# A change to a kernel

A Trainium2 kernel in raw Bass. Each change is traced through the code before it is run; then its result is given, and at the end why.

## The inputs

From the reference program:

~~~python
kernel_name = 'mk_flamingo_gated_d2_seqx_r4_0006f3'
~~~

The reference program's inputs, by name, type and shape:

~~~text
x: float32 [16, 256, 512]
ctx_2048: float32 [16, 256, 512]
g_xattn: float32 [2]
g_ffn: float32 [2]
L0_xattn_w: float32 [512]
L0_xattn_u: float32 [512]
L0_ffn_gate_w: float32 [8, 512]
L0_ffn_w_gate: float32 [8, 256, 512]
L0_ffn_w_up: float32 [8, 256, 512]
L0_ffn_w_down: float32 [8, 512, 256]
L0_ffn_sh_gate: float32 [512, 512]
L0_ffn_sh_up: float32 [512, 512]
L0_ffn_sh_down: float32 [512, 512]
L0_ffn_se_gate_w: float32 [1, 512]
L1_ffn_gate_w: float32 [64, 512]
L1_ffn_w_gate: float32 [64, 512, 352]
L1_ffn_w_up: float32 [64, 512, 352]
L1_ffn_w_down: float32 [64, 352, 512]
L1_ffn_sw_gate: float32 [512, 704]
L1_ffn_sw_up: float32 [512, 704]
L1_ffn_sw_down: float32 [704, 512]
~~~

## The kernel

This version passes the check below. Parts that the changes do not touch are left out, as marked.

~~~python
import numpy as np
import concourse.bass as bass
from concourse import mybir
from contextlib import ExitStack
F32 = mybir.dt.float32
BF16 = mybir.dt.bfloat16
F32R = mybir.dt.float32r
I32 = mybir.dt.int32
U32 = mybir.dt.uint32
ALU = mybir.AluOpType
ACT = mybir.ActivationFunctionType
AX = mybir.AxisListType
P = 128
B, T, C = 16, 256, 512
N = B * T
# ... lines 16 to 20 left out
E1, H1, S1, K1, CAP = 64, 352, 704, 6, 64
# ... lines 22 to 30 left out
WAYS1, SLOTS1, AHEAD1 = 8, 4, 3
PAIRS1 = E1 // 2
# ... lines 33 to 39 left out
def wait(eng, sem, value):
    if not isinstance(value, int) or value > 0:
        eng.wait_ge(sem, value)
def alone(eng):
    eng.nop(nofuse=True)
class Chain:
    def __init__(self, eng, sem, per_turn):
        self.eng, self.sem, self.per, self.n, self.base = eng, sem, per_turn, 0, 0
# ... lines 48 to 61 left out
        self.first = isinstance(i, int) and i == 0
        self.last = isinstance(i, int) and i == count - 1
        self.third = not isinstance(i, int) or i >= 2
    def before(self):
        wrap = self.s == 0
        return Turn(self.i - 1, self.round - wrap, (self.s - 1) % self.ways, self.count, self.ways)
# ... lines 68 to 70 left out
def first(count, ways=2):
    return Turn(0, 0, 0, count, ways)
def last(count, ways=2):
    return Turn(count - 1, count // ways - 1, ways - 1, count, ways)
# ... lines 75 to 90 left out
class Memory:
    def __init__(self, nc, phase):
        self.nc, self.phase, self.stack = nc, phase, ExitStack()
    def sb(self, name, shape, dt=F32):
        return self.stack.enter_context(self.nc.sbuf_tensor(self.phase + name, shape, dt))
    def ps(self, name, shape=(P, 512), dt=F32):
        return self.stack.enter_context(self.nc.psum_tensor(self.phase + name, list(shape), dt))
    def sem(self, name):
        return self.stack.enter_context(self.nc.semaphore(self.phase + name))
# ... lines 100 to 105 left out
def setup(nc, io, c):
    with Memory(nc, "setup_") as m:
# ... lines 108 to 117 left out
        with nc.Block() as block:
            @block.sync
            def _(sp):
# ... lines 121 to 125 left out
                for d in (io["xn0"], io["xn1"], io["out"]):
                    sp.dma_start(d[N:N + DUMMY, :], zeros[:]).then_inc(stored, 16)
# ... lines 128 to 135 left out
            def _(pool):
                nc.gpsimd.memset(c.ident[:], 0.0).then_inc(made, 1)
# ... lines 138 to 170 left out
            def _(dve):
# ... lines 172 to 174 left out
                nc.vector.tensor_scalar(fill[:, :, 0], slot_low[:], float(N), None, ALU.add).then_inc(dve_s, 1)
                nc.vector.memset(fill[:, :, 1], UNUSED).then_inc(dve_s, 1)
                nc.vector.tensor_copy(c.ident16[:], c.ident[:]).then_inc(dve_s, 1)
                nc.vector.tensor_scalar(c.base0[:], c.expert_no[:, 0:E0], float(N), None, ALU.mult).then_inc(dve_s, 1)
# ... lines 179 to 183 left out
                nc.vector.tensor_scalar(c.gate_half[:], c.gate[:], 0.5, None, ALU.mult).then_inc(dve_s, 1)
                dve.wait_ge(const_s, 64)
                nc.vector.tensor_scalar(c.u_neg[:], c.u[:], -1.0, None, ALU.mult).then_inc(dve_s, 1)
                nc.vector.tensor_scalar(c.gate_neg[:], c.gate[:], -0.5, None, ALU.mult).then_inc(dve_s, 1)
                nc.vector.tensor_scalar(c.gate_quarter[:], c.gate[:], 0.25, None, ALU.mult).then_inc(dve_s, 1)
class Norm:
# ... lines 190 to 208 left out
    def pool(self, nc, pool, b):
# ... lines 210 to 212 left out
        nc.gpsimd.tensor_scalar(self.var[:], self.mv[:, :, 1], EPS, None, ALU.add).then_inc(self.rstd_s, 1)
        nc.gpsimd.tensor_scalar(self.neg[:], self.mv[:, :, 0], -1.0, None, ALU.mult).then_inc(self.rstd_s, 1)
# ... lines 215 to 217 left out
        nc.gpsimd.tensor_tensor(self.shift[:], self.neg[:], self.rstd[:], ALU.mult).then_inc(self.rstd_s, 1)
    def act(self, nc, act, b, out, x):
        act.wait_ge(self.rstd_s, 4 * b.i + 4)
        for j in range(TJ):
            nc.scalar.activation(out[:, j, :], x[:, j, :], ACT.Identity, bias=self.shift[:, j:j + 1],
                                 scale=self.rstd[:, j:j + 1]).then_inc(self.done_s, 1)
# ... lines 224 to 229 left out
        ins = nc.tensor.matmul(out, a[i], b[j], start=start and n == 0, stop=stop and n == 2)
    return ins
def wkv_phase(nc, io, c):
    with Memory(nc, "wkv_") as m:
# ... lines 234 to 245 left out
        sg = [m.sb(f"silu_gate_{s}", [P, T]) for s in range(2)]
        hT = m.sb("hT", [P, M0, T])
# ... lines 248 to 256 left out
        slot = m.sb("slot", [P, TJ, E0])
# ... lines 258 to 260 left out
        pair = [m.sb(f"pair_{s}", [P, TJ, K0, 3], I32) for s in range(2)]
# ... lines 262 to 284 left out
        with nc.Block() as block:
# ... lines 286 to 406 left out
            def _(act):
# ... lines 408 to 423 left out
                def bonus_exp(b, t, u, sign, made):
                    act.wait_ge(wkv_c, WKV_STEPS * b.i + 7)
                    wait(act, y_done, b.i)
                    for k in range(KC):
                        nc.scalar.activation(t[:, k, :], aq[:, k, :], ACT.Relu, bias=u[:, k:k + 1], scale=sign).then_inc(exps, 1)
                    act.wait_ge(exps, EXP_STEPS * b.i + made)
                    nc.scalar.activation(t[:], t[:], ACT.Exp, scale=-1.0).then_inc(exps, 1)
# ... lines 431 to 439 left out
                def gaps(b):
                    act.wait_ge(gap_s, b.i + 1)
                    nc.scalar.activation(tgap[:], gap[:], ACT.Tanh, scale=0.5).then_inc(tgap_s, 1)
                def tanh_gate(b, n):
                    act.wait_ge(gu_s, M0 * b.i + n + 1)
                    nc.scalar.activation(tg[n % 2][:], ffn_ps[n % 2][:, 0:T], ACT.Tanh, scale=0.5).then_inc(tg_s, 1)
# ... lines 446 to 474 left out
            def _(pool):
                def enter(b):
                    pool.wait_ge(exps, EXP_STEPS * b.i + 5)
                    nc.gpsimd.tensor_tensor(e2v[:], e2[:], vT[b.s][:], ALU.mult).then_inc(products, 1)
                def bonus(b):
                    pool.wait_ge(exps, EXP_STEPS * b.i + 10)
                    nc.gpsimd.tensor_tensor(ev[:], em[:], vT[b.s][:], ALU.mult).then_inc(products, 1)
                def quotient(b):
                    pool.wait_ge(wkv_c, WKV_STEPS * b.i + 16)
                    nc.gpsimd.tensor_tensor(aq[:], aq[:], em[:], ALU.add).then_inc(products, 1)
                    pool.wait_ge(wkv_c, WKV_STEPS * b.i + 17)
                    pool.wait_ge(products, 4 * b.i + 2)
                    nc.gpsimd.tensor_tensor(am[:], am[:], ev[:], ALU.add).then_inc(products, 1)
                def scatter(b):
                    pool.wait_ge(pair_s, b.i + 1)
                    alone(pool)
                    for j in range(TJ):
                        for k in range(K0):
                            nc.gpsimd.indirect_dma_start(
                                io["list0"], bass.IndirectOffsetOnAxis(ap=pos[b.s][:, j, k:k + 1], axis=0),
                                pair[b.s][:, j, k, :], None).then_inc(scat[b.s], 16)
# ... lines 496 to 513 left out
            def _(dve):
# ... lines 515 to 541 left out
                def divide(b):
# ... lines 543 to 547 left out
                    v.tensor_tensor(yT[:], am[:], aq[:], ALU.mult).then_inc(y_done, 1)
                def residual(b):
                    wait(dve, x2_out[b.s], 16 * b.round)
                    for j in range(TJ):
                        dve.wait_ge(y_tr, 2 * b.i + j + 1)
                        v.scalar_tensor_tensor(x1[b.s][:, j, :], post_ps[j][:], c.gate[:, 0:1], x[b.s][:, j, :],
                                               ALU.mult, ALU.add).then_inc(x1_s, 1)
# ... lines 555 to 557 left out
                def route(b):
# ... lines 559 to 571 left out
                    v.tensor_tensor(gap[:, :, 0:1], top[:, :, 0:1], top[:, :, 1:2], ALU.subtract).then_inc(gap_s, 1)
# ... lines 573 to 581 left out
                    v.tensor_tensor(chosen[:], hot[:, :, 0, :], hot[:, :, 1, :], ALU.add).then_inc(chosen_s, 1)
                def slots(b):
# ... lines 584 to 596 left out
                    scaled = posts.did(v.tensor_scalar(ssc[:], tgap[:, :, 1], 1.0, c.gate_quarter[:, 2:3], ALU.add, ALU.mult))
# ... lines 598 to 608 left out
                def hidden(b, n):
# ... lines 610 to 616 left out
                    v.tensor_tensor(hT[:, n, :], sg[s][:], ffn_ps[s][:, T:2 * T], ALU.mult).then_inc(freed, 1)
                def shared(b, j):
                    dve.wait_ge(down_s, TJ * b.i + j + 1)
                    v.scalar_tensor_tensor(x1[b.s][:, j, :], ffn_ps[j][:], ssc[:, j:j + 1], x1[b.s][:, j, :],
                                           ALU.mult, ALU.add).then_inc(freed, 1)
                def turn(b):
                    one, two = not b.first and b.before(), b.third and b.before().before()
# ... lines 624 to 671 left out
def routed0_phase(nc, io, c):
    with Memory(nc, "routed0_") as m:
        HW = H0 // P
        wgu = c.wgu0
        wdn = m.sb("wdn", [P, E0, HW, C])
# ... lines 677 to 683 left out
        pair = [m.sb(f"pair_{s}", [P, 3], I32) for s in range(WAYS0)]
        xg = [m.sb(f"xg_{s}", [P, C]) for s in range(SLOTS0)]
        xT = [m.sb(f"xT_{s}", [P, KC, P]) for s in range(2)]
        sg, h = (m.sb(n, [P, H0]) for n in ("silu_gate", "h"))
        hT = [m.sb(f"hT_{z}", [P, H0], F32R) for z in ("high", "low")]
        ys = [m.sb(f"ys_{s}", [P, C]) for s in range(SLOTS0)]
        xt_ps = [m.ps(f"xt_ps{n}") for n in range(2)]
        gu_ps = [m.ps(f"gu_ps{n}") for n in range(2)]
        ht_ps = m.ps("ht_ps")
        y_ps = [m.ps(f"y_ps{n}") for n in range(2)]
        table = m.sem("table_steps")
        pair_in = [m.sem(f"pair_in{s}") for s in range(SLOTS0)]
# ... lines 696 to 698 left out
        silu_s, h_s = m.sem("silu_done"), m.sem("h_done")
        ht_s, ht_ev, y_s, ys_s = m.sem("h_transposed"), m.sem("h_evacuated"), m.sem("y_ready"), m.sem("y_scaled")
        placed = [m.sem(f"rows_placed{s}") for s in range(SLOTS0)]
        with nc.Block() as block:
            def uses(t):
                return t.round * (WAYS0 // SLOTS0) + t.s // SLOTS0 + 1
            @block.sync
            def _(sp):
                for e in range(E0):
                    sp.dma_start(wdn[:, e], io["w_down0"][e].rearrange("(k p) n -> p k n", p=P)).then_inc(c.weights0_in, 16)
                sp.wait_ge(table, TABLE_STEPS0)
                def turn(t):
                    wait(sp, placed[t.s % SLOTS0], 16 * (uses(t) - WAYS0 // SLOTS0))
                    alone(sp)
                    wait(sp, pair_in[t.s % SLOTS0], 16 * (uses(t) - 1))
                    alone(sp)
                    at = sp.value_load(row_i[0:1, bass.ds(t.i, 1)], min_val=0, max_val=LIST0 - P)
                    sp.dma_start(pair[t.s][:], io["list0"][bass.ds(at, P), :]).then_inc(pair_in[t.s % SLOTS0], 16)
                turns(sp, TILES0, turn, WAYS0)
            @block.gpsimd
            def _(pool):
                def gather(t):
# ... lines 721 to 723 left out
                    pool.wait_ge(pair_in[t.s % SLOTS0], 16 * uses(t))
# ... lines 725 to 728 left out
                def place(t):
                    pool.wait_ge(ys_s, t.i + 1)
                    alone(pool)
                    nc.gpsimd.indirect_dma_start(io["y0"], bass.IndirectOffsetOnAxis(ap=pair[t.s][:, 1:2].bitcast(U32), axis=0),
                                                 ys[t.s % SLOTS0][:], None, bounds_check=K0 * N - 1, oob_is_err=False).then_inc(placed[t.s % SLOTS0], 16)
# ... lines 734 to 749 left out
            def _(pe):
                def inputs(t):
                    pe.wait_ge(xg_in[t.s % SLOTS0], 16 * uses(t))
# ... lines 753 to 758 left out
                def gate_up(t, e):
                    pe.wait_ge(xt_ev, t.i + 1)
                    wait(pe, h_s, t.i - 1)
# ... lines 762 to 767 left out
                def hidden(t):
                    pe.wait_ge(h_s, t.i + 1)
# ... lines 770 to 773 left out
                def down(t, e):
# ... lines 775 to 777 left out
                    wait(pe, ys_s, t.i)
# ... lines 779 to 783 left out
                    ins.then_inc(y_s, 1)
# ... lines 785 to 800 left out
            def _(act):
# ... lines 802 to 805 left out
                def hidden(t):
                    act.wait_ge(ht_s, t.i + 1)
                    wait(act, y_s, t.i)
                    nc.scalar.copy(hT[0][:], ht_ps[:, 0:H0]).then_inc(ht_high, 1)
                def turn(t):
                    if not t.last:
                        inputs(t.after())
                    if t.first:
                        act.wait_ge(c.weights0_in, 16 * 3 * E0)
                        for e in range(E0):
                            nc.scalar.copy(wdn_parts[0][:, e], wdn[:, e]).then_inc(high_s, 1)
# ... lines 817 to 819 left out
                    wait(act, h_s, t.i)
                    nc.scalar.activation(sg[:], gu_ps[t.s % 2][:, 0:H0], ACT.Silu).then_inc(silu_s, 1)
# ... lines 822 to 825 left out
            def _(dve):
# ... lines 827 to 850 left out
                def hidden(t):
                    dve.wait_ge(silu_s, t.i + 1)
                    wait(dve, ht_s, t.i)
                    v.tensor_tensor(h[:], sg[:], gu_ps[t.s % 2][:, H0:], ALU.mult).then_inc(h_s, 1)
                def outputs(t):
                    dve.wait_ge(ht_high, t.i + 1)
                    alone(dve)
                    v.tensor_tensor(hT[1][:], ht_ps[:, 0:H0], hT[0][:], ALU.subtract).then_inc(ht_ev, 1)
                def scaled(t):
                    dve.wait_ge(y_s, t.i + 1)
                    wait(dve, placed[t.s % SLOTS0], 16 * (uses(t) - 1))
                    v.tensor_scalar(ys[t.s % SLOTS0][:], y_ps[t.s % 2][:], pair[t.s][:, 2:3].bitcast(F32), None, ALU.mult).then_inc(ys_s, 1)
# ... lines 863 to 868 left out
                for e in range(E0):
                    dve.wait_ge(high_s, e + 1)
                    v.tensor_tensor(wdn_parts[1][:, e], wdn[:, e], wdn_parts[0][:, e], ALU.subtract).then_inc(low_s, 1)
# ... lines 872 to 874 left out
def attention_phase(nc, io, c):
    with Memory(nc, "attn_") as m:
# ... lines 877 to 892 left out
        sg = [m.sb(f"silu_gate_{s}", [P, T]) for s in range(2)]
        hT = [m.sb(f"hT_{z}", [P, M1, T], F32R) for z in ("high", "low")]
# ... lines 895 to 907 left out
        slot, over = m.sb("slot", [P, TJ, E1]), m.sb("over", [P, TJ, E1])
# ... lines 909 to 911 left out
        pair = [m.sb(f"pair_{s}", [P, TJ, K1, 2], I32) for s in range(2)]
# ... lines 913 to 920 left out
        merged = m.sem("routed_merged")
# ... lines 922 to 937 left out
        with nc.Block() as block:
# ... lines 939 to 953 left out
            def _(sp):
                def load(b):
# ... lines 956 to 959 left out
                    wait(sp, merged, K0 * b.i)
# ... lines 961 to 989 left out
                for n in range(PARTS):
# ... lines 991 to 999 left out
                    else:
                        k = n - KC
                        sp.dma_start(stage[n % 2][0:width(k), 0:C], io["sw_down"][k * P:k * P + width(k), :]).then_inc(staged[n % 2], 16)
# ... lines 1003 to 1008 left out
            def _(pe):
# ... lines 1010 to 1092 left out
                def down(b, j):
                    pe.wait_ge(freed, FB1 * b.i + TJ + M1 + j + 1 + (j == 0))
                    for k in range(M1):
                        ins = product(nc, ffn_ps[j][:], [h[0:width(k), k, j * P:(j + 1) * P] for h in hT],
                                      [w[0:width(k), k, :] for w in wd], k == 0, k == M1 - 1)
                    ins.then_inc(down_s, 1)
                def behind(b, u):
# ... lines 1100 to 1107 left out
                    if u == (3 if b.last else 4):
                        ranks(b)
                def turn(b):
                    for u in range(UNITS):
# ... lines 1112 to 1114 left out
                        elif not b.last:
                            scores(b.after(), 0)
                        if PRE_AT <= u < PRE_AT + 2 and not b.last:
                            pre(b.after(), u - PRE_AT)
                        if u == 0 and b.third:
# ... lines 1120 to 1139 left out
            def _(act):
                def emptied(b, n, dst, scale=1.0):
                    for j in range(TJ):
                        act.wait_ge(tr_s[j], n + 1)
                        nc.scalar.activation(columns(dst, j), blocks(tr_ps[j]), ACT.Copy, scale=scale).then_inc(tr_ev[j], 1)
# ... lines 1145 to 1171 left out
                def tanh_gate(b, n):
                    act.wait_ge(gu_s, M1 * b.i + n + 1)
                    nc.scalar.activation(tg[n % 2][0:width(n)], ffn_ps[n % 2][0:width(n), 0:T], ACT.Tanh, scale=0.5).then_inc(tg_s, 1)
# ... lines 1175 to 1189 left out
                def turn(b):
                    exps(b, 0)
                    for u in range(UNITS):
# ... lines 1193 to 1201 left out
                        if PRE_AT <= u < PRE_AT + 2 and not b.last:
# ... lines 1203 to 1207 left out
                        if u == PRE_AT - 1 and not b.last:
# ... lines 1209 to 1219 left out
            def _(pool):
# ... lines 1221 to 1226 left out
                def merge(b):
                    pool.wait_ge(x_in[b.s], 16 * (1 + K0) * (b.round + 1))
                    for k in range(K0):
                        if k:
                            pool.wait_ge(merged, K0 * b.i + k)
                        nc.gpsimd.tensor_tensor(x[b.s][:], x[b.s][:], y0[:, k], ALU.add).then_inc(merged, 1)
                def scatter(b):
                    pool.wait_ge(pair_s, b.i + 1)
                    alone(pool)
                    for j in range(TJ):
                        for k in range(K1):
                            nc.gpsimd.indirect_dma_start(
                                io["list1"], bass.IndirectOffsetOnAxis(ap=pos[b.s][:, j, k:k + 1], axis=0),
                                pair[b.s][:, j, k, :], None, bounds_check=E1 * CAP - 1, oob_is_err=False).then_inc(scat[b.s], 16)
                def turn(b):
                    if not b.first:
                        norm2.pool(nc, pool, b.before())
                    if not b.last:
                        merge(b.after())
# ... lines 1246 to 1251 left out
                merge(FIRST)
# ... lines 1253 to 1260 left out
            def _(dve):
                posts = Chain(dve, post_c, POST_STEPS1)
                v = nc.vector
                def norm_pre(b):
                    dve.wait_ge(merged, K0 * (b.i + 1))
                    norm1.dve(nc, dve, b, x[b.s])
                def maxima(b, u):
                    dve.wait_ge(score_s, UNITS * b.i + u + 1)
                    for j in range(TJ):
                        v.tensor_reduce(nmax[u % 2][:, :, j], score_ps[:, :, j * P:(2 * j + 1) * P],
                                        AX.X, ALU.max, negate=True).then_inc(max_s, 1)
# ... lines 1272 to 1274 left out
                def outputs(b, g):
# ... lines 1276 to 1280 left out
                    v.tensor_tensor(at[:, :, 4 * g:4 * g + 4, :], o[:, :, :, 0:D],
                                    r.unsqueeze(3).to_broadcast([P, TJ, 4, D]), ALU.mult).then_inc(out_ev, 1)
                def residual(b):
                    dve.wait_ge(out_ev, UNITS // 2 * (b.i + 1))
                    wait(dve, x3_out[b.s], 16 * b.round)
                    v.scalar_tensor_tensor(x3[b.s][:].rearrange("p j c -> p (j c)"), at[:].rearrange("p j h d -> p (j h d)"),
                                           c.gate[:, 1:2], x[b.s][:].rearrange("p j c -> p (j c)"), ALU.mult, ALU.add).then_inc(x3_s, 1)
                    dve.wait_ge(x3_s, b.i + 1)
                    norm2.dve(nc, dve, b, x3[b.s])
                def logit_max(b):
                    dve.wait_ge(logit_s, b.i + 1)
                    v.tensor_reduce(nlmax[:], route_ps[:, 0:TJ * E1].rearrange("p (j e) -> p j e", j=TJ), AX.X, ALU.max,
                                    negate=True).then_inc(nlmax_s, 1)
                def route(b):
                    dve.wait_ge(es_s, TJ * (b.i + 1))
                    posts.need(posts.did(v.reciprocal(esr[:], essum[:])))
                    for j in range(TJ):
                        n = posts.did(v.tensor_scalar(es[:, j, :], es[:, j, :], esr[:, j:j + 1], None, ALU.mult))
# ... lines 1299 to 1308 left out
                def choose(b):
                    posts.need(posts.n)
                    for j in range(TJ):
                        n = posts.did(v.tensor_tensor(hot[:, j], c.expert_no[:].unsqueeze(1).to_broadcast([P, K1, E1]),
                                                      self_[:, j, :].unsqueeze(2).to_broadcast([P, K1, E1]), ALU.is_equal))
                    posts.need(n)
                    wait(dve, rank_s, b.i)
                    with nc.allow_low_precision(reason="each sum is 0 or 1"):
                        v.tensor_reduce(chosen[:], hot[:].rearrange("p j k e -> p j e k"), AX.X, ALU.add).then_inc(chosen_s, 1)
                def slots(b):
# ... lines 1319 to 1321 left out
                    n = posts.did(v.tensor_tensor(slot[:], route_ps[:, TJ * E1:2 * TJ * E1].rearrange("p (j e) -> p j e", e=E1),
                                                  c.base1[:].unsqueeze(1).to_broadcast(every), ALU.add))
                    posts.need(n)
                    posts.need(posts.did(v.tensor_tensor(over[:], slot[:], limit[:].unsqueeze(1).to_broadcast(every), ALU.is_ge)))
                    posts.need(posts.did(v.scalar_tensor_tensor(slot[:].rearrange("p j e -> p (j e)"), over[:].rearrange("p j e -> p (j e)"),
                                                                float(2 * E1 * CAP), slot[:].rearrange("p j e -> p (j e)"), ALU.mult, ALU.add)))
                    for j in range(TJ):
                        n = posts.did(v.tensor_tensor(pick[:, j], hot[:, j], slot[:, j, :].unsqueeze(1).to_broadcast([P, K1, E1]), ALU.mult))
                    numbered = posts.did(v.tensor_copy(pair[b.s][:, :, :, 0], tok[:].unsqueeze(2).to_broadcast([P, TJ, K1])))
                    posts.did(v.tensor_scalar(pair[b.s][:, :, :, 1].bitcast(F32), top[:, :, 0:K1], c.gate[:, 3:4], None, ALU.mult))
                    posts.did(v.tensor_tensor(c.base1[:], c.base1[:], route_ps[:, 2 * TJ * E1:(2 * TJ + 1) * E1], ALU.add))
                    posts.need(n)
                    n = posts.did(v.tensor_reduce(posf[:].rearrange("p j k -> p (j k)"), pick[:].rearrange("p j k e -> p (j k) e"),
                                                  AX.X, ALU.add))
                    posts.need(numbered)
                    posts.did(v.tensor_scalar(tok[:], tok[:], float(T), None, ALU.add))
                    posts.need(n)
                    v.tensor_copy(pos[b.s][:], posf[:]).then_inc(pair_s, 1)
                def hidden(b, n):
# ... lines 1341 to 1343 left out
                    posts.need(posts.did(v.scalar_tensor_tensor(sg[s][0:r], tg[s][0:r], 1.0, ffn_ps[s][0:r, 0:T], ALU.add, ALU.mult)))
                    posts.need(posts.did(v.tensor_tensor(sg[s][0:r], sg[s][0:r], up, ALU.mult)))
                    if n == 0:
                        wait(dve, down_s, TJ * b.i)
                    posts.need(posts.did(v.tensor_copy(hT[0][0:r, n, :], sg[s][0:r])))
                    v.tensor_tensor(hT[1][0:r, n, :], sg[s][0:r], hT[0][0:r, n, :], ALU.subtract).then_inc(freed, 1)
                def shared(b, j):
                    dve.wait_ge(down_s, TJ * b.i + j + 1)
                    v.scalar_tensor_tensor(x3[b.s][:, j, :], ffn_ps[j][:], c.gate_half[:, 3:4], x3[b.s][:, j, :],
                                           ALU.mult, ALU.add).then_inc(freed, 1)
                def ffn_inputs(b):
                    posts.turn(b.i)
                    for j in range(TJ):
                        dve.wait_ge(xn_high, TJ * b.i + j + 1)
                        v.tensor_tensor(columns(xnT[1], j), blocks(ffn_ps[j]), columns(xnT[0], j), ALU.subtract).then_inc(freed, 1)
                def split_weights(u):
                    for n in range(2 * u, min(2 * u + 2, PARTS)):
                        dve.wait_ge(high_s, n + 1)
                        w, (high, low) = weight_part(n)
                        v.tensor_tensor(low, w, high, ALU.subtract).then_inc(low_s, 1)
                def turn(b):
                    for u in range(UNITS):
# ... lines 1366 to 1370 left out
                        if u == 0 and b.third:
                            for j in range(TJ):
                                shared(b.before().before(), j)
                        if u == PRE_AT - 2 and not b.last:
# ... lines 1375 to 1390 left out
                        if u == UNITS - 1 and not b.last:
                            maxima(b.after(), 0)
                        if u % 2:
                            outputs(b, u // 2)
                    residual(b)
                v.engine_nop().then_inc(freed, 2)
                for ins in (v.tensor_scalar(c.base1[:], c.expert_no[:], float(CAP), None, ALU.mult),
                            v.tensor_scalar(limit[:], c.expert_no[:], float(CAP), float(CAP), ALU.mult, ALU.add),
                            v.tensor_scalar(tok[:], c.token_no[:], -float(N), None, ALU.add)):
                    ins.then_inc(init_s, 1)
                dve.wait_ge(init_s, 3)
                norm_pre(FIRST)
                maxima(FIRST, 0)
                turns(dve, B, turn)
                for j in range(TJ):
                    shared(LAST.before(), j)
                ffn_inputs(LAST)
                logit_max(LAST)
                route(LAST)
                choose(LAST)
                for n in range(2):
                    hidden(LAST, n)
                slots(LAST)
                for n in range(2, M1):
                    hidden(LAST, n)
                for j in range(TJ):
                    shared(LAST, j)
def routed1_phase(nc, io, c):
    with Memory(nc, "routed1_") as m:
        HW = -(-H1 // P)
        FULL = H1 // P
        REST = H1 - FULL * P
        HALVES = [slice(0, CAP), slice(CAP, 2 * CAP)]
# ... lines 1424 to 1440 stand in the diff
        xg_in = [m.sem(f"rows_gathered{s}") for s in range(SLOTS1)]
        added = [m.sem(f"rows_added{s}") for s in range(SLOTS1)]
        xt_s, xt_ev = m.sem("x_transposed"), m.sem("x_evacuated")
# ... lines 1444 to 1449 stand in the diff
            def uses(q):
# ... lines 1451 to 1466 stand in the diff
                    for z in range(2):
                        sp.dma_start(wgu[slot][z][:].rearrange("p z k n -> p (z k n)"), of("w_gu1", 2 * q.i + z)).then_inc(up_in[slot], 16)
                    if later(q):
                        sp.wait_ge(y_s, q.i - SLOTS1 + 1)
                        alone(sp)
                    for z in range(2):
                        sp.dma_start(wdn[slot][z][:, 0:FULL, :].rearrange("p k n -> p (k n)"), of("w_down1", 2 * q.i + z)
                                     ).then_inc(down_in[slot], 16)
                        sp.dma_start(wdn[slot][z][0:REST, FULL, :], of("w_down1_rest", 2 * q.i + z)).then_inc(down_in[slot], 16)
                rounds(sp, PAIRS1, turn, WAYS1)
            @block.gpsimd
            def _(pool):
                def gather(q):
# ... lines 1480 to 1518 stand in the diff
                    pe.wait_ge(xg_in[q.s % SLOTS1], 16 * uses(q))
                    wait(pe, xt_ev, q.i)
                    alone(pe)
                    for k in range(KC):
                        ins = nc.tensor.transpose(blocks(xt_ps)[:, k, :], xg[q.s % SLOTS1][:, k * P:(k + 1) * P], c.ident[:])
                    ins.then_inc(xt_s, 1)
                def projection(q, n, bank, done):
                    for k in range(KC):
                        for z, half in enumerate(HALVES):
                            ins = nc.tensor.matmul(bank[half, 0:H1], xT[q.s % 2][:, k, half], wgu[q.s % SLOTS1][z][:, n, k, :],
                                                   start=(k == 0), stop=(k == KC - 1))
                    ins.then_inc(done, 1)
                def gate(q):
                    pe.wait_ge(xt_ev, q.i + 1)
                    pe.wait_ge(up_in[q.s % SLOTS1], 32 * uses(q))
                    wait(pe, h_s, q.i - 1)
                    alone(pe)
                    projection(q, 0, gate_ps[q.s % 2], gate_s)
                def up(q):
                    projection(q, 1, up_ps[q.s % 2], up_s)
                def hidden(q):
                    pe.wait_ge(h_s, q.i + 1)
                    wait(pe, ht_ev, q.i)
                    alone(pe)
                    for k in range(HW):
                        ins = nc.tensor.transpose(blocks(ht_ps)[:, k, :], h[:, k * P:(k + 1) * P], c.ident[:])
                    ins.then_inc(ht_s, 1)
# ... lines 1546 to 1587 stand in the diff
                def hidden(q):
# ... lines 1589 to 1613 stand in the diff
        self.ident16 = m.sb("ident16", [P, P], BF16)
        self.before = m.sb("before", [P, P], BF16)
        self.ones = m.sb("ones", [P, P], BF16)
        self.causal = m.sb("causal", [P, 3 * P], BF16)
        self.half_power = m.sb("half_power", [P, TJ])
        self.expert_no = m.sb("expert_no", [P, E1])
        self.token_no = m.sb("token_no", [P, TJ])
        self.tile_no = m.sb("tile_no", [P, TILES0])
        self.w, self.u, self.u_neg = m.sb("w", [P, KC]), m.sb("u", [P, KC]), m.sb("u_neg", [P, KC])
        self.gate = m.sb("gate", [P, 4])
        self.gate_half = m.sb("gate_half", [P, 4])
        self.gate_neg = m.sb("gate_neg", [P, 4])
        self.gate_quarter = m.sb("gate_quarter", [P, 4])
        self.base0 = m.sb("base0", [P, E0])
        self.base1 = m.sb("base1", [P, E1])
def build(nc, io):
    with Memory(nc, "") as m:
        c = Constants(m)
        with Memory(nc, "first_ffn_") as f:
            c.wgu0 = f.sb("wgu", [P, E0, KC, 2 * H0])
            c.weights0_in = f.sem("weights_in")
            for phase in (setup, wkv_phase, routed0_phase):
                phase(nc, io, c)
        for phase in (attention_phase, routed1_phase):
            phase(nc, io, c)
def laid_out(i):
    def turned(a):
        return np.ascontiguousarray(np.swapaxes(a, -1, -2))
    def by_partition(a):
        e, r, n = a.shape
        return np.swapaxes(a.reshape(e, r // P, P, n), 1, 2)
    i = {k: np.ascontiguousarray(v) for k, v in i.items()}
    return {
        "x": i["x"].reshape(N, C), "ctx": i["ctx_2048"].reshape(N, C),
# ... lines 1648 to 1654 left out
        "w_gu1": np.ascontiguousarray(np.stack([by_partition(i["L1_ffn_w_gate"]), by_partition(i["L1_ffn_w_up"])], axis=2)
                                      ).reshape(E1, P, 2 * KC * H1),
        "w_down1": np.ascontiguousarray(by_partition(i["L1_ffn_w_down"][:, :H1 // P * P])).reshape(E1, P, H1 // P * C),
        "w_down1_rest": np.ascontiguousarray(i["L1_ffn_w_down"][:, H1 // P * P:]),
# ... lines 1659 to 1661 left out
SCRATCH = {"x2": ((N, C), F32), "xn0": ((N + DUMMY, C), F32), "xn1": ((N + DUMMY, C), F32),
           "list0": ((LIST0, 3), I32), "y0": ((K0 * N, C), F32), "list1": ((E1 * CAP, 2), I32)}
def kernel(**inputs):
# ... lines 1665 to 1668 left out
    io = {name: nc.dram_tensor(f"in_{name}", a.shape, mybir.dt.from_np(a.dtype), kind="ExternalInput").ap()
          for name, a in arrays.items()}
    io["out"] = nc.dram_tensor("out_0", (N + DUMMY, C), F32, kind="ExternalOutput").ap()
    for name, (shape, dt) in SCRATCH.items():
        io[name] = nc.dram_tensor(name, shape, dt, kind="Internal").ap()
    build(nc, io)
    r = _run(nc, [{f"in_{name}": a for name, a in arrays.items()}], core_ids=[0])
    return r.results[0]["out_0"][:N].reshape(B, T, C)
~~~

## The check

Each version is built for the chip and then run in the instruction-level simulator with its race detector on. The run must end, and the outputs must be finite and agree with the reference within bounds. A version can fail by a data race, a semaphore race, a deadlock, NaN or inf, wrong values, a read of memory that it has not written, or a refusal by the build. The simulator fills memory that was never written with NaN and refuses most reads of bytes that still belong to an earlier tile.

## Change 1, to the kernel above

~~~diff
--- before.py
+++ after.py
@@ -1424,17 +1424,21 @@
         wgu = [[m.sb(f"wgu_{s}_{z}", [P, 2, KC, H1]) for z in "ab"] for s in range(SLOTS1)]
         wdn = [[m.sb(f"wdn_{s}_{z}", [P, HW, C]) for z in "ab"] for s in range(SLOTS1)]
         pair = [m.sb(f"pair_{s}", [P, 2], I32) for s in range(WAYS1)]
-        second = [m.sb(f"second_{s}", [CAP, 2], I32) for s in range(WAYS1)]
+        token = [m.sb(f"token_{s}", [P, 1]) for s in range(2)]
+        same = [m.sb(f"same_{s}", [P, P]) for s in range(2)]
+        twice, spare, apart = m.sb("twice", [P, 1]), m.sb("spare", [P, 1]), m.sb("apart", [P, 1])
+        place = [m.sb(f"place_{s}", [P, 1], I32) for s in range(2)]
         xg = [m.sb(f"xg_{s}", [P, C]) for s in range(SLOTS1)]
         xT = [m.sb(f"xT_{s}", [P, KC, P]) for s in range(2)]
         sg = m.sb("silu_gate", [P, H1])
         h = m.sb("h", [P, HW * P])
         hT = m.sb("hT", [P, HW, P])
-        ys = [m.sb(f"ys_{s}", [P, C]) for s in range(2)]
+        ys = m.sb("ys", [P, C])
+        ym = [m.sb(f"ym_{s}", [P, C]) for s in range(2)]
         xt_ps, ht_ps = m.ps("xt_ps"), m.ps("ht_ps")
         gate_ps = [m.ps(f"gate_ps{n}") for n in range(2)]
         up_ps = [m.ps(f"up_ps{n}") for n in range(2)]
-        y_ps = [m.ps(f"y_ps{n}") for n in range(2)]
+        y_ps, merged_ps = m.ps("y_ps"), m.ps("merged_ps")
         up_in = [m.sem(f"gate_up_in{s}") for s in range(SLOTS1)]
         down_in = [m.sem(f"down_in{s}") for s in range(SLOTS1)]
         pair_in = [m.sem(f"pair_in{s}") for s in range(SLOTS1)]
@@ -1444,6 +1448,8 @@
         ht_s, ht_ev = m.sem("h_transposed"), m.sem("h_evacuated")
         gate_s, up_s, silu_s, h_s = m.sem("gate"), m.sem("up"), m.sem("silu_done"), m.sem("h_done")
         y_s, ys_s, zeros_s = m.sem("y_ready"), m.sem("y_scaled"), m.sem("zeros_made")
+        token_s, ids_s, same_s, place_c = m.sem("token_numbers"), m.sem("ids_spread"), m.sem("same_made"), m.sem("place_steps")
+        merged_s, ym_s = m.sem("merged"), m.sem("merged_read")
         with nc.Block() as block:
             def of(name, e):
                 return io[name][bass.ds(e, 1)].rearrange("a r n -> (a r) n")
@@ -1451,16 +1457,17 @@
                 return q.round * (WAYS1 // SLOTS1) + q.s // SLOTS1 + 1
             def later(q):
                 return not isinstance(q.i, int) or q.i >= SLOTS1
+            def third(q):
+                return not isinstance(q.i, int) or q.i >= 2
             @block.sync
             def _(sp):
                 def turn(q):
                     slot = q.s % SLOTS1
-                    wait(sp, added[slot], 32 * (uses(q) - WAYS1 // SLOTS1))
+                    wait(sp, added[slot], 16 * (uses(q) - WAYS1 // SLOTS1))
                     alone(sp)
-                    wait(sp, pair_in[slot], 32 * (uses(q) - 1))
+                    wait(sp, pair_in[slot], 16 * (uses(q) - 1))
                     alone(sp)
                     sp.dma_start(pair[q.s][:], io["list1"][bass.ds(q.i * P, P), :]).then_inc(pair_in[slot], 16)
-                    sp.dma_start(second[q.s][:], io["list1"][bass.ds(q.i * P + CAP, CAP), :]).then_inc(pair_in[slot], 16)
                     if later(q):
                         sp.wait_ge(up_s, q.i - SLOTS1 + 1)
                         alone(sp)
@@ -1480,39 +1487,36 @@
                     if later(q):
                         pool.wait_ge(xt_s, q.i - SLOTS1 + 1)
                         alone(pool)
-                    pool.wait_ge(pair_in[q.s % SLOTS1], 32 * uses(q))
+                    pool.wait_ge(pair_in[q.s % SLOTS1], 16 * uses(q))
                     alone(pool)
                     nc.gpsimd.indirect_dma_start(xg[q.s % SLOTS1][:], None, io["xn1"],
                                                  bass.IndirectOffsetOnAxis(ap=pair[q.s][:, 0:1].bitcast(U32), axis=0)
                                                  ).then_inc(xg_in[q.s % SLOTS1], 16)
                 def add(q):
-                    pool.wait_ge(ys_s, q.i + 1)
+                    pool.wait_ge(ym_s, q.i + 1)
                     alone(pool)
                     if not q.first:
-                        pool.wait_ge(added[q.before().s % SLOTS1], 32 * uses(q.before()))
+                        pool.wait_ge(added[q.before().s % SLOTS1], 16 * uses(q.before()))
                         alone(pool)
-                    for z, (half, rows_of) in enumerate(zip(HALVES, (pair[q.s], second[q.s]))):
-                        if z:
-                            pool.wait_ge(added[q.s % SLOTS1], 32 * uses(q) - 16)
-                            alone(pool)
-                        nc.gpsimd.indirect_dma_start(io["out"], bass.IndirectOffsetOnAxis(ap=rows_of[0:CAP, 0:1].bitcast(U32), axis=0),
-                                                     ys[q.s % 2][half, :], None, compute_op=ALU.add).then_inc(added[q.s % SLOTS1], 16)
+                    nc.gpsimd.indirect_dma_start(io["out"], bass.IndirectOffsetOnAxis(ap=place[q.s % 2][:].bitcast(U32), axis=0),
+                                                 ym[q.s % 2][:], None, compute_op=ALU.add).then_inc(added[q.s % SLOTS1], 16)
                 def turn(q):
                     if not isinstance(q.i, int) or q.i < PAIRS1 - AHEAD1:
                         ahead = q
                         for _ in range(AHEAD1):
                             ahead = ahead.after()
                         gather(ahead)
-                    if not q.first:
-                        add(q.before())
+                    if third(q):
+                        add(q.before().before())
                 ahead = first(PAIRS1, WAYS1)
                 for n in range(AHEAD1):
                     gather(ahead)
                     ahead = ahead.after()
                 turns(pool, PAIRS1, turn, WAYS1)
+                add(last(PAIRS1, WAYS1).before())
                 add(last(PAIRS1, WAYS1))
                 for s in range(SLOTS1):
-                    pool.wait_ge(added[s], 32 * (PAIRS1 // SLOTS1))
+                    pool.wait_ge(added[s], 16 * (PAIRS1 // SLOTS1))
             @block.tensor
             def _(pe):
                 def inputs(q):
@@ -1546,42 +1550,67 @@
                 def down(q):
                     pe.wait_ge(ht_ev, q.i + 1)
                     pe.wait_ge(down_in[q.s % SLOTS1], 64 * uses(q))
-                    wait(pe, ys_s, q.i - 1)
+                    wait(pe, ys_s, q.i)
                     alone(pe)
                     for k in range(HW):
                         r = min(P, H1 - k * P)
                         for z, half in enumerate(HALVES):
-                            ins = nc.tensor.matmul(y_ps[q.s % 2][half, :], hT[0:r, k, half], wdn[q.s % SLOTS1][z][0:r, k, :],
+                            ins = nc.tensor.matmul(y_ps[half, :], hT[0:r, k, half], wdn[q.s % SLOTS1][z][0:r, k, :],
                                                    start=(k == 0), stop=(k == HW - 1))
                     ins.then_inc(y_s, 1)
+                def ids(q):
+                    pe.wait_ge(token_s, q.i + 1)
+                    wait(pe, same_s, q.i)
+                    alone(pe)
+                    nc.tensor.matmul(ht_ps[:, HW * P:], token[q.s % 2][:].to_broadcast([P, P]), c.ident[:],
+                                     start=True, stop=True).then_inc(ids_s, 1)
+                def merge(q):
+                    pe.wait_ge(ys_s, q.i + 1)
+                    pe.wait_ge(same_s, q.i + 1)
+                    wait(pe, ym_s, q.i)
+                    alone(pe)
+                    nc.tensor.matmul(merged_ps[:], same[q.s % 2][:], ys[:], start=True, stop=True).then_inc(merged_s, 1)
                 def turn(q):
                     if not q.last:
                         inputs(q.after())
                     gate(q)
+                    if third(q):
+                        merge(q.before().before())
                     if not q.first:
                         hidden(q.before())
                     up(q)
                     if not q.first:
                         down(q.before())
+                    ids(q)
                 inputs(first(PAIRS1, WAYS1))
-                pe.wait_ge(zeros_s, 1)
+                pe.wait_ge(zeros_s, 3)
                 turns(pe, PAIRS1, turn, WAYS1)
+                merge(last(PAIRS1, WAYS1).before())
                 hidden(last(PAIRS1, WAYS1))
                 down(last(PAIRS1, WAYS1))
+                merge(last(PAIRS1, WAYS1))
             @block.scalar
             def _(act):
                 def inputs(q):
                     act.wait_ge(xt_s, q.i + 1)
                     wait(act, up_s, q.i - 1)
                     nc.scalar.copy(xT[q.s % 2][:].rearrange("p k t -> p (k t)"), xt_ps[:]).then_inc(xt_ev, 1)
+                def scaled(q):
+                    act.wait_ge(y_s, q.i + 1)
+                    wait(act, merged_s, q.i)
+                    nc.scalar.activation(ys[:], y_ps[:], ACT.Copy, scale=pair[q.s][:, 1:2].bitcast(F32)).then_inc(ys_s, 1)
                 def turn(q):
                     if not q.last:
                         inputs(q.after())
+                    if third(q):
+                        scaled(q.before().before())
                     act.wait_ge(gate_s, q.i + 1)
                     wait(act, h_s, q.i)
                     nc.scalar.activation(sg[:], gate_ps[q.s % 2][:, 0:H1], ACT.Silu).then_inc(silu_s, 1)
                 inputs(first(PAIRS1, WAYS1))
                 turns(act, PAIRS1, turn, WAYS1)
+                scaled(last(PAIRS1, WAYS1).before())
+                scaled(last(PAIRS1, WAYS1))
             @block.vector
             def _(dve):
                 v = nc.vector
@@ -1589,25 +1618,50 @@
                     dve.wait_ge(ht_s, q.i + 1)
                     wait(dve, y_s, q.i)
                     v.tensor_copy(hT[:].rearrange("p k t -> p (k t)"), ht_ps[:, 0:HW * P]).then_inc(ht_ev, 1)
-                def scaled(q):
-                    dve.wait_ge(y_s, q.i + 1)
-                    two = q.before().before()
-                    if not isinstance(q.i, int) or q.i >= 2:
-                        dve.wait_ge(added[two.s % SLOTS1], 32 * uses(two))
-                    v.tensor_scalar(ys[q.s % 2][:], y_ps[q.s % 2][:], pair[q.s][:, 1:2].bitcast(F32), None, ALU.mult).then_inc(ys_s, 1)
+                def number(q):
+                    dve.wait_ge(pair_in[q.s % SLOTS1], 16 * uses(q))
+                    alone(dve)
+                    v.tensor_copy(token[q.s % 2][:], pair[q.s][:, 0:1]).then_inc(token_s, 1)
+                def places(q):
+                    dve.wait_ge(ids_s, q.i + 1)
+                    if third(q):
+                        two = q.before().before()
+                        dve.wait_ge(merged_s, q.i - 1)
+                        alone(dve)
+                        dve.wait_ge(added[two.s % SLOTS1], 16 * uses(two))
+                    v.tensor_scalar(same[q.s % 2][:], ht_ps[:, HW * P:], token[q.s % 2][:], None, ALU.is_equal).then_inc(same_s, 1)
+                    dve.wait_ge(same_s, q.i + 1)
+                    v.tensor_reduce(twice[CAP:, :], same[q.s % 2][CAP:, 0:CAP], AX.X, ALU.add).then_inc(place_c, 1)
+                    v.tensor_tensor(apart[:], spare[:], token[q.s % 2][:], ALU.subtract).then_inc(place_c, 1)
+                    dve.wait_ge(place_c, 3 * q.i + 2)
+                    v.scalar_tensor_tensor(place[q.s % 2][:], apart[:], twice[:], token[q.s % 2][:], ALU.mult, ALU.add).then_inc(place_c, 1)
+                def merged(q):
+                    dve.wait_ge(merged_s, q.i + 1)
+                    dve.wait_ge(place_c, 3 * q.i + 3)
+                    if third(q):
+                        two = q.before().before()
+                        alone(dve)
+                        dve.wait_ge(added[two.s % SLOTS1], 16 * uses(two))
+                    v.tensor_copy(ym[q.s % 2][:], merged_ps[:]).then_inc(ym_s, 1)
                 def turn(q):
+                    number(q)
+                    if third(q):
+                        merged(q.before().before())
                     if not q.first:
                         hidden(q.before())
                     dve.wait_ge(silu_s, q.i + 1)
                     dve.wait_ge(up_s, q.i + 1)
                     wait(dve, ht_s, q.i)
                     v.tensor_tensor(h[:, 0:H1], sg[:], up_ps[q.s % 2][:, 0:H1], ALU.mult).then_inc(h_s, 1)
-                    if not q.first:
-                        scaled(q.before())
+                    places(q)
                 v.memset(h[:, H1:], 0.0).then_inc(zeros_s, 1)
+                v.memset(twice[:], 0.0).then_inc(zeros_s, 1)
+                v.tensor_scalar(spare[:], c.token_no[:, 0:1], float(N), None, ALU.add).then_inc(zeros_s, 1)
+                dve.wait_ge(zeros_s, 3)
                 turns(dve, PAIRS1, turn, WAYS1)
+                merged(last(PAIRS1, WAYS1).before())
                 hidden(last(PAIRS1, WAYS1))
-                scaled(last(PAIRS1, WAYS1))
+                merged(last(PAIRS1, WAYS1))
 class Constants:
     def __init__(self, m):
         self.ident = m.sb("ident", [P, P])
~~~

### Trace

1. Hunks in order.
 - SBUF: `second` goes. `token`, `same`, `place` (two each), `twice`, `spare`, `apart` and `ym` (two) arrive, and `ys` becomes single.
 - PSUM: `y_ps` becomes one bank, `merged_ps` is new.
 - Semaphores: `token_s`, `ids_s`, `same_s`, `place_c`, `merged_s`, `ym_s`.
 - Sync queue: one pair load per tile, and `pair_in` and `added` count by 16.
 - Pool: one accumulating scatter of 128 rows at `place`, two tiles behind.
 - PE: `ids`, `merge`, and `down` waiting on `ys_s` q.i.
 - ACT: takes over `scaled`.
 - DVE: `number`, `places`, `merged`, and three start instructions on `zeros_s`.

2. PSUM space: xt 1, ht 1, gate 2, up 2, y 1, merged 1 make 8 banks, which is the full count. `HW` is 3, so `ht_ps[:, HW * P:]` is columns 384 to 511, 128 of them, inside the bank. SBUF loses two `second` tiles' worth of need and gains about 3 KiB per partition at most.

3. Counts. With 8 ways and 4 slots, tile 5 has uses 2. The pair load of tile 8 (round 1, s 0, uses 3) waits `added[0]` at 16, which is tile 0's scatter, the last user of `pair[0]`. Final wait: 32 tiles / 4 slots = 8 uses, 16*8 = 128. These agree.

4. Does the deeper pipeline deadlock? In trip 2, ACT `scaled(0)` needs y_s 1, from `down(0)` in PE trip 1. PE `merge(0)` needs ys_s 1 and same_s 1, both available. DVE `merged(0)` needs merged_s 1. `hidden(1)` gives ht_ev 2, then `down(1)` needs ys_s 1, then `ids(2)` gives ids_s 3. `places(2)` needs merged_s 1 and added for tile 0. Pool `add(0)` needs ym_s 1, already given by `merged(0)`. Middle trip 10 repeats this with shifts. The tail runs merge(30), hidden(31), down(31), merge(31) against scaled(30), scaled(31) and merged(30), hidden(31), merged(31), then add(30), add(31). No cycle appears.

5. Single `ys` and `y_ps`: `down(q)` waits ys_s >= q, so tile q-1 was read. `scaled(q)` waits merged_s >= q, so `merge(q-1)` has read `ys`. `merge(q)` waits ym_s >= q, so `merged_ps` was read. `ym[q % 2]` and `place[q % 2]` are rewritten after `added` of tile q-2. `same[q % 2]` is rewritten after merged_s q-1. These close.

6. The arithmetic of the merge. `ids` computes token broadcast transposed against identity, giving token[n] in every partition. `same` is symmetric, so `merge` gives every row the sum over equal tokens. `twice` on partitions 64 to 127 is 1 if the first half has the same token, and 0 on the first half through the memset. `place` is token + (spare - token) * twice, so a duplicate row goes to its `spare` number.

7. Bank sharing in `ht_ps`. `places(0)` reads columns 384 to 511 after `h_s` reached 1 on the same queue. In PE trip 1, `hidden(0)` waits `h_s` >= 1 and writes columns 0 to 383 of the same bank. Does any wait carry same_s 1 to it? `gate(1)` waits h_s 0, up_in and xt_ev. There is no `merge` in trip 1. In trip 10, `merge(8)` waits same_s 9, while `places(9)` gives 10. So the DVE read and PE write of one bank are unordered, though the bytes are disjoint. PE has `gate(q)`, eight fp32 matmuls of 352 columns, between `ids(q-1)` and this write, so an actual overlap needs a late `places`. The Trainium skill's PSUM page says that two engines in one bank and quadrant at once is an error even at disjoint columns. This is a real exposure, dependent on schedule or on a bank-level detector.

8. What is `spare`? The line is `v.tensor_scalar(spare[:], c.token_no[:, 0:1], float(N), None, ALU.add)`. The intention is N + p, inside `out`'s `N + DUMMY` rows. Its value rests on `c.token_no` at this phase. The lines that fill it and the wkv routing are left out, but the attention phase prints a constraint: `tok = c.token_no - float(N)`.

9. Run that constraint. In attention, the first `slots` copies `tok` into `pair[..., 0]` and only afterwards adds `float(T)`. Those numbers are later the row indices into `xn1` and `out`, so the first block must be 0 to 255. Therefore `c.token_no` equals N + p + 128j on entry to attention. Sixteen blocks of T = 256 advance a counter by exactly 4096 = N, which fits an earlier phase that advanced it. Attention's printed lines write `tok`, not `c.token_no`.

10. So in routed1 `c.token_no[:, 0]` is 4096 + p, and `spare` is 8192 + p, not 4096 + p. Could `DUMMY` be large enough? Setup stores one SBUF tile `zeros[:]` into `d[N:N + DUMMY, :]`, whose rows are partitions, so `DUMMY` is at most 128 and `out` ends by row 4224. Index 8192 + p is out of range.

11. Is the index used? Only where `twice` is 1. Each token picks 6 of 64 experts, about 384 wishes per expert against CAP 64, so lists hold early tokens. A token in expert 2q has about 5/63 chance to have picked 2q+1, giving several shared tokens over 32 pairs of 64-row lists. At p = 70, token 300: 300 + (8262 - 300) * 1 = 8262. The new scatter carries no `oob_is_err=False`, so nothing drops it.

12. Operand legality: Pool reads only SBUF `ym` and `place`; ACT and DVE read one PSUM input each; fp32 ids up to 8320 are exact. `zeros_s` at 3 covers `twice` and `spare` before use.

13. Ranking: the out-of-range scatter follows from the data at the first pair with a shared token. The bank conflict of step 7 is unordered yet separated by a long run of matmuls. The forecast is an access out of bounds on `out`, with the bank race the alternative.

Verdict before the run: it reads memory that it has not written, or goes out of bounds (chance of passing: 5 in 100).

### Result

The version failed with a data race.

~~~text
PsumBankConflict: PSUM bank conflict (core 0): PE WRITE(routed1_ht_ps) and the earlier DVE READ(routed1_ht_ps) both use PSUM bank 1, partitions 0-31, and nothing orders them: the earlier instruction is DVE instruction #2738 and engine PE is only synchronized with DVE instructions through #2737.
Prior Instruction I-14271 : DVE TensorScalarPtr wait:S[routed1_ids_spread]>=1 out=[dt.float32@routed1_same_0_set:[[128, 128], [1, 128]]] in=[dt.float32@routed1_ht_ps_set+384:[[512, 128], [1, 128]], dt.float32@routed1_token_0_set:[[1, 128], [1, 1]]] op0=AluOpType.is_equal reverse0=False op1=AluOpType.bypass reverse1=False apply_transpose=False is_tensor_scalar_addr=False is_scalar_tensor_tensor=False is_tensor_tensor_scan=False negate_second_output=False  update:S[routed1_same_made]++1
Current Instruction I-12770 :  PE Matmult out=[dt.float32@routed1_ht_ps_set:[[512, 128], [1, 128]]] in=[dt.float32@ident_set:[[128, 128], [1, 128]], dt.float32@routed1_h_set:[[384, 128], [1, 128]]] start_tensor_calc=True stop_tensor_calc=True is_transpose=True tile_size=(128, 128) tile_position=(0, 0) 
~~~

## Trying a fix

Step 7: DVE #2738 is `places(0)` reading `routed1_ht_ps` columns 384 onward; PE, synchronized through #2737, starts `hidden(0)`. PE's `hidden` needs a `same_s` wait. Steps 8 to 10 give the second fault: `spare` adds N twice, so that constant becomes 0.0.

~~~diff
--- before.py
+++ after.py
@@ -1543,4 +1543,5 @@
                 def hidden(q):
                     pe.wait_ge(h_s, q.i + 1)
+                    pe.wait_ge(same_s, q.i + 1)
                     wait(pe, ht_ev, q.i)
                     alone(pe)
@@ -1657,5 +1658,5 @@
                 v.memset(h[:, H1:], 0.0).then_inc(zeros_s, 1)
                 v.memset(twice[:], 0.0).then_inc(zeros_s, 1)
-                v.tensor_scalar(spare[:], c.token_no[:, 0:1], float(N), None, ALU.add).then_inc(zeros_s, 1)
+                v.tensor_scalar(spare[:], c.token_no[:, 0:1], 0.0, None, ALU.add).then_inc(zeros_s, 1)
                 dve.wait_ge(zeros_s, 3)
                 turns(dve, PAIRS1, turn, WAYS1)
~~~

`places(q)` depends on `ids(q)` and on merges and adds of earlier tiles, all issued before PE's `hidden(q)`, so the new wait adds no cycle. The opposite direction already holds through `ht_ev` before `ids`. `spare` becomes N + p, inside `out` if `DUMMY` is 128. A remaining risk is a smaller `DUMMY`. Chance of passing: 77 in 100.

The patched version passed the check.

The run confirms that both edits together pass the check; neither was tested alone, and the patched version was not run on a chip. The new `same_s` wait cures the bank conflict. It gives up any overlap of `hidden(q)` with the compare in `places(q)`, which itself waits for `added` of tile q-2. That `DUMMY` is 128 remains a guess at a left-out line. The forecast's "all issued before PE's `hidden(q)`" is a matter of PE's program order for `ids(q)` and the merges only. Pool issues the adds, and the add of tile q-2 needs no PE work after `merge(q-2)`, so the new wait still closes no cycle.

## Why change 1 failed

The deciding rule is that two engines may not use one PSUM bank and quadrant at once, even at disjoint columns. The check applies it, and it is the rule of the Trainium skill's PSUM page.

Before the change `ht_ps` held only the transposes, and `wait(pe, ht_ev, q.i)` covered their one reader.

For `spare` the rule is that an index must lie within the rows of `out`. Attention's `tok` starts at `c.token_no` minus N, so `c.token_no` already holds N.

A chip is exposed whenever the two accesses to the bank overlap: error 1004 and likely wrong data (not run).

The trace in hindsight. Step 7 found the pair, then discounted it: "an actual overlap needs a late `places`". The check asks whether anything orders the accesses, so the intervening `gate` matmuls do not matter. Step 13 ranked it below the scatter, yet `hidden(0)` is in trip 1 and `add(0)` is first issued in Pool's trip 2, after `ym_s` 1, which needs `merge(0)` in PE's trip 2. The trip numbers already in steps 4 and 7 showed which is met first.

The second fault, of steps 8 to 11, follows from the printed code, and the patched version lacks it. That it would have gone out of bounds is likely, not run; the 5/63 estimate in step 11 assumes random routing.

Step 2 is wrong on `second`: `WAYS1` is 8, so eight tiles of 8 bytes per partition went. The conclusion on space stands. Step 3 is wrong to call tile 0's scatter the last user of `pair[0]`: the new scatter reads `place` and `ym`, and the last reader of `pair[0]` is `scaled(0)` on ACT. The wait on `added[0]` still covers it, because that scatter follows `ym_s`, `merged_s` and `ys_s` of tile 0.

To carry over. When a change places new data in spare columns of a PSUM bank, check that every access by another engine to the same bank and quadrant, read or write, is ordered before or after each new access, and rank an unordered pair by the trip it first occurs in, whatever work lies between.
